# A change to a kernel

A Trainium2 kernel in raw Bass. Each change is traced through the code before it is run; then its result is given, and at the end why.

## The inputs

From the reference program:

~~~python
kernel_name = 'mk_sandwich_d1_jaxref_r8_4e9f6f'
~~~

The reference program's inputs, by name, type and shape:

~~~text
L0_attn_x: float32 [8, 256, 256]
L0_attn_w_down_q: float32 [192, 256]
L0_attn_b_down_q: float32 [192]
L0_attn_w_up_q: float32 [256, 192]
L0_attn_b_up_q: float32 [256]
L0_attn_w_down_kv: float32 [64, 256]
L0_attn_b_down_kv: float32 [64]
L0_attn_w_up_k: float32 [256, 64]
L0_attn_b_up_k: float32 [256]
L0_attn_w_up_v: float32 [256, 64]
L0_attn_b_up_v: float32 [256]
L0_attn_wq_r: float32 [256, 192]
L0_attn_bq_r: float32 [256]
L0_attn_wk_r: float32 [256, 64]
L0_attn_bk_r: float32 [256]
L0_attn_wo: float32 [256, 256]
L0_attn_bo: float32 [256]
L0_ffn_router_w: float32 [8, 256]
L0_ffn_gate_up_proj: float32 [8, 256, 1024]
L0_ffn_down_proj: float32 [8, 512, 256]
L0_ffn_shared_gate_w: float32 [256, 512]
L0_ffn_shared_up_w: float32 [256, 512]
L0_ffn_shared_down_w: float32 [512, 256]
~~~

## The kernel

This version passes the check below. Parts that the changes do not touch are left out, as marked.

~~~python
from contextlib import ExitStack
import numpy as np
import concourse.bass as bass
from concourse import mybir
ALU = mybir.AluOpType
ACT = mybir.ActivationFunctionType
AX = mybir.AxisListType.X
F32 = mybir.dt.float32
F32R = mybir.dt.float32r
BF16 = mybir.dt.bfloat16
F16 = mybir.dt.float16
I32 = mybir.dt.int32
U32 = mybir.dt.uint32
P = 128
B, S, D = 8, 256, 256
H, HD = 16, 16
DQ, DKV = 192, 64
T = B * S
E, FI = 8, 512
KT = D // P
FK = FI // P
NSLOT = T // P + E - 1
NRING = 4
NUSED = T // P
EPS = 1e-5
THETA = 10000.0
UH = 8
# ... lines 28 to 33 stand in the diff
VW = 3 * VC
PVW = 2 * VC
ROW = 772
REG = P + T
C_H, C_X, C_ID, C_Y = 0, D, 2 * D, 2 * D + 4
# ... lines 39 to 42 left out
def _cols(table, names):
    at = 0
    for name, n in names:
        table[name] = (at, at + n)
        at += n
    return at
# ... lines 49 to 54 left out
NG = _cols(G_COLS, [("g0", FI), ("g1", FI), ("u0", FI), ("u1", FI), ("d0", D), ("d1", D), ("d2", D), ("d3", D)])
K_COLS = {}
NK = _cols(K_COLS, [("tab", S), ("selq", P), ("selk", P), ("lt", P), ("ident", P), ("w8", E), ("ebase", E), ("e", E),
                    ("last", E),
                    ("slot", NSLOT), ("from", NSLOT), ("p", 1), ("tok", T // P)])
NKA = K_COLS["ident"][0]
B_COLS = {n: i for i, n in enumerate(["ct0", "ct1", "qa", "ka", "qb", "kb", "rqa", "rka", "rqb", "rkb", "t"])}
def rope_tables():
    exps = np.arange(0, D, 2, dtype=np.float32)
    tn = np.float32(1.0) / (np.float32(THETA) ** exps / np.float32(D))
    ang = np.outer(np.arange(S, dtype=np.float32), tn).astype(np.float32)
    cos, sin = np.cos(ang), np.sin(ang)
    turns = np.nonzero((cos != 1).any(0) | (sin != 0).any(0))[0]
    return cos, sin, 2 * (int(turns.max()) + 1)
# ... lines 69 to 79 stand in the diff
        self.parts.sort(key=lambda p: p[0])
    def advance(self, part):
# ... lines 82 to 84 left out
        except StopIteration:
            self.parts.remove(part)
    def run(self):
        while self.parts:
# ... lines 89 to 95 stand in the diff
                return
            first = min(t for t, _ in starts)
            self.advance(next(p for t, p in starts if t <= first + self.SLACK))
def flat(after):
    for t in after:
        if isinstance(t, list):
# ... lines 102 to 104 left out
class Queue:
    def __init__(self, sem, plan, latency):
        self.sem, self.plan, self.n, self.items, self.clock = sem, plan, 0, [], 0
        self.latency = latency
    def queue(self, fn, own, after, ns):
        self.items.append((fn, after, own, self.plan.slot))
        self.clock = max(self.clock, self.plan.ready(self, after)) + ns
    def __call__(self, fn, ns, *after):
        self.queue(fn, None, after, ns)
        self.n += 1
        self.plan.end[self.sem, self.n] = self.clock
        return (self.sem, self.n)
    def mark(self, fn, flag, ns, *after):
        self.queue(fn, flag, after, ns)
        flag.n += 1
        self.plan.end[flag.sem, flag.n] = self.clock
        return (flag.sem, flag.n)
    def dma(self, fn, slot, size, *after, ns=630):
        self.queue(fn, slot, after, ns)
        slot.n += 16
        self.plan.end[slot.sem, slot.n] = self.clock + 2000 + size / 200
        return (slot.sem, slot.n)
    def raw(self, fn, *after):
        self.queue(fn, False, after, 0)
    def run(self, eng, at=0, slot=NUSED, n=0, seen={}):
        seen = dict(seen)
        while at < len(self.items):
            if self.items[at][3] == slot:
                with eng.If_lt(self.used, slot + 1):
                    self.rest(eng, at, slot, n, dict(seen))
                with eng.Else():
                    self.run(eng, at, slot + 1, n, seen)
                return
            n += self.emit(eng, self.items[at], seen)
            at += 1
    def rest(self, eng, at, slot, n, seen):
# ... lines 141 to 149 left out
        for item in self.items[at:]:
            own = item[2]
            if item[3] is None or item[3] < slot:
                n += catch_up()
                n += self.emit(eng, item, seen)
            elif own is None or (own and own.by == 16):
                s, by = (self.sem, 1) if own is None else (own.sem, own.by)
                skipped[s] = by + (skipped[s] if s in skipped else 0)
        catch_up()
    def emit(self, eng, item, seen):
        fn, after, own, _ = item
# ... lines 161 to 165 left out
        if own is None:
# ... lines 167 to 169 left out
        return int(own is None)
class Slot:
    def __init__(self, sem, by=16):
        self.sem, self.by, self.n = sem, by, 0
# ... lines 174 to 182 stand in the diff
        self.idle.append((i, list(toks)))
def cols(a):
    return int(np.prod(a.shape[1:]))
def build(nc, x, wts, bcol, brow, shw, gate_up, down, cst, zrow, out):
    with ExitStack() as top:
        top.enter_context(nc.allow_low_precision("operands are split into exact parts"))
        _build(nc, top, x, wts, bcol, brow, shw, gate_up, down, cst, zrow, out)
def _build(nc, top, x, wts, bcol, brow, shw, gate_up, down, cst, zrow, out):
    def sem(name):
        return top.enter_context(nc.semaphore(name))
# ... lines 193 to 200 left out
    def sb_in(ctx, side=None):
        return lambda name, shape, dt: ctx.enter_context(nc.sbuf_tensor(name, shape, dt, side=side))
    psum = [top.enter_context(nc.psum_tensor(f"bank{i}", [P, 512], F32)) for i in range(8)]
# ... lines 204 to 227 left out
    def mms(o, pairs, *after):
        yield pe, after
        for i, (l, r) in enumerate(pairs):
            t = mm(o, l, r, i == 0, i == len(pairs) - 1, *(after if i == 0 else ()))
        return t
    def trs(pairs, *after):
        yield pe, after
        for n, (o, i) in enumerate(pairs):
# ... lines 236 to 238 left out
    def a_fn(o, i, func, *after, bias=None, scale=1.0):
        ns = 0.833 * cols(i) + 60 + 45 * (bias is not None) + 45 * (not isinstance(scale, float))
# ... lines 241 to 246 left out
    def tt(q, o, a, b, op, *after):
        yield q, after
        return q(lambda e: e.tensor_tensor(o, a, b, op),
                 1.04 * cols(o) + 65 if q is dve else 1.73 * cols(o) + 240, *after)
# ... lines 251 to 261 left out
    def red(o, i, op, *after):
        yield dve, after
        return dve(lambda e: e.tensor_reduce(o, i, AX, op), 1.04 * cols(i) + 65, *after)
# ... lines 265 to 276 left out
    done = {}
    def need(*keys):
        keys = [q for q in keys if not (isinstance(q, tuple) and q[0] not in ("stk_free", "nmp_free") and q[1] < 0)]
        while any(q not in done for q in keys):
            yield None
        return [done[q] for q in keys]
    def rsqrt(v, n, t, on_pool):
# ... lines 284 to 297 left out
        t0 = yield from need("half")
        yield pool, [t, t0]
        return y, pool(lambda e: e.tensor_tensor(y, a, mhalf[:, 0:n], ALU.pow), 290 + 170 * n, t, t0)
    def stats(rows, *after, on_pool=True):
        n = len(rows)
        mv = tiny(2 * n).rearrange("p (t c) -> p t c", t=n)
        ts_ = []
        for i in range(n):
            bn = tiny(6)
            yield dve, after
            t = dve(lambda e, bn=bn, i=i: e.bn_stats(bn, rows[i]), 335, *after)
            ts_.append((bn, t))
        for i, (bn, t) in enumerate(ts_):
            yield dve, [t]
            t = dve(lambda e, bn=bn, i=i: e.bn_aggr(mv[:, i, :], bn), 75, t)
        rs, t = yield from rsqrt(mv[:, :, 1], n, t, on_pool)
        return mv, rs, t
# ... lines 315 to 328 left out
    vr = sb("vr", [P, 2, H, HD], F32)
    nmp = [sb(f"nmp{i}", [P, 2, 32], F32R) for i in range(2)]
    nmt = [sb(f"nmt{i}", [P, 64], F32R) for i in range(2)]
    pf = Ring([sb(f"pf{i}", [P, 1024], F32) for i in range(NPF)])
    pq = Ring([(sb(f"ph{i}", [P, 1024], F16), sb(f"pl{i}", [P, 1024], F16)) for i in range(NPQ)])
    sums = Ring([sb(f"sums{i}", [P, 8 * VC + 8], F32) for i in range(2)])
# ... lines 335 to 337 left out
    tht = Ring([sb(f"tht{i}", [P, S], F32) for i in range(2)])
# ... lines 339 to 347 left out
    yb = sb("yb", [P, 2, D], F32)
    h2 = sb("h2", [P, 2, D], F32)
    wh = sb("wh", [P, NW], F32R)
    wl = sb("wl", [P, NW], F32R)
    rowo = sb("rowo", [P, D], F32R)
    ones128 = sb("ones128", [P, P], F32R)
    avg = [sb(f"av{i}", [P, 2, H, HD], F32) for i in range(2)]
# ... lines 355 to 360 left out
    bufs = {}
    for name, shape, dt in (("hT", [P, KT, P], F32R), ("hTl", [P, KT, P], F32R), ("aT", [P, FK, P], F32R),
                            ("aTl", [P, FK, P], F32R), ("th", [P, FI], F32)):
        bufs[name] = [sb(f"{name}{i}", shape, dt) for i in range(2)]
# ... lines 365 to 369 left out
    rows_y = sb("rows_y", [P, NSOON, D], F32)
# ... lines 371 to 375 left out
    def w(name, parts):
        a, b = W_COLS[name]
        return parts[:, a:b]
    def g(name, parts, m=None):
        a, b = G_COLS[name]
# ... lines 381 to 390 stand in the diff
    w_parts = [("dn", 0, a2), ("tv", a2, ar), ("up", ar, br), ("vo", br, NW)]
    brw = avg[0][:, :, :, :].rearrange("p t h d -> p (t h d)")
    def loads(b):
        free = yield from need(("x_free", b - 2))
        done["x", b] = yield from dma(xr[b % 2][:, :, :], xv[b], f"x{b % 2}", free)
        if b == 0:
            done["k"] = yield from dma(kc[:, :], cst[:, NKA:NK], "k")
            for i, (n, a, c) in enumerate(w_parts):
# ... lines 399 to 404 left out
    def zeros():
        toks = []
        for e_ in range(E):
            yield from need(("nm", e_ + ZERO_AT))
            toks.append((yield from dma(scr[REG * e_:REG * e_ + P, :], zrow.broadcast_to([P, ROW]), "zeros")))
        done["zeros"] = toks[-1]
    def fills():
        t = []
        done["wz"] = t = yield from fill(pool, wl[64:P, a2:b2].bitcast(F32), 0.0, t)
        done["half"] = t = yield from fill(pool, mhalf[:, :], -0.5, t)
# ... lines 415 to 417 left out
        done["o64"] = t = yield from fill(pool, ones128[:, :].bitcast(F32), 1.0, t)
# ... lines 419 to 421 left out
        for i in range(2):
            done["nmp_free", i - 2] = t = yield from fill(pool, nmp[i][:, :, :].bitcast(F32), 0.0, t)
            t = yield from fill(pool, vv[i][:, :, :, :], 0.0, t)
            t = yield from fill(pool, vv[i][:, :, :, HD:HD + 1], 1.0, t)
        done["vz"] = t
        t = yield from fill(pool, oneb[:, :], 1.0, t)
        t0 = yield from need("ka")
        done["lt"] = yield from cp(pool, ltb[:, :], k("lt"), t0, t)
    def row_biases():
        t = yield from need("rb", "rz")
        for a, c in ((rowv, slice(0, D)), (rowo, slice(D, 2 * D))):
# ... lines 433 to 435 left out
        done["rowb"] = t
# ... lines 437 to 453 left out
    def shared_weights():
        t = yield from need("s_dn", "s_tv", "s_up", "s_vo")
# ... lines 456 to 469 left out
    def proj1(b):
        xb = xr[b % 2]
        t, = yield from need(("x", b))
        mv, rs, t = yield from stats([xb[:, i, :] for i in range(2)], t)
        for i in range(2):
# ... lines 475 to 481 stand in the diff
        free = yield from need(("hT_free", b - 1))
        bv = bk[:, :].rearrange("p (k t) -> p k t", k=KT)
        t1 = yield from a_copy(hth[:, :, :], bv, t, free)
        t2 = yield from tt(dve, htl[:, :, :], bv, hth[:, :, :], ALU.subtract, t1, free)
# ... lines 486 to 492 stand in the diff
                                for kk in range(KT) for q, r in ((wh, hth), (wl, hth), (wh, htl))], t1, t2, fr, tw)
# ... lines 494 to 497 left out
        t1 = yield from a_fn(c0h[:, :], p0, ACT.Identity, t, tw, free, bias=b0)
        t1 = yield from a_fn(q2[0:64, :], p1[0:64, :], ACT.Identity, t, tw, free, bias=b1[0:64, :])
        t1 = yield from a_fn(kv2[0:64, :], p1[64:128, :], ACT.Identity, t, tw, free, bias=b1[64:128, :])
        t2 = yield from stt(dve, c0l[:, :], p0, b0, c0h[:, :], ALU.add, ALU.subtract, t1, free)
        t2 = yield from stt(dve, q2[64:128, :], p1[0:64, :], b1[0:64, :], q2[0:64, :], ALU.add, ALU.subtract, t1, free)
        t2 = yield from stt(dve, kv2[64:128, :], p1[64:128, :], b1[64:128, :], kv2[0:64, :], ALU.add, ALU.subtract,
                            t1, free)
        gb.give(i_, t2)
# ... lines 506 to 510 left out
    def k_pairs(b, n):
        kv2 = ct[b % 2][3]
# ... lines 513 to 519 stand in the diff
        gb.give(i_, done["rot", b])
    def up(b, half):
# ... lines 522 to 528 stand in the diff
            done["um_free", b] = t
        else:
            done["ct_qk", b] = t
        free = yield from need(("qk_free", u - 2))
        for i in range(2):
            t1 = yield from a_fn(qk[half][:, 2 * i, :], bk[:, i * S:(i + 1) * S], ACT.Identity, t, free, t0,
                                 bias=bq[:, 2 * half + i:2 * half + i + 1])
        for i in range(2):
            t2 = yield from stt(dve, qk[half][:, 2 * i + 1, :], bk[:, i * S:(i + 1) * S],
                                bq[:, 2 * half + i:2 * half + i + 1], qk[half][:, 2 * i, :], ALU.add, ALU.subtract, t1, free)
        gb.give(i_, t2)
        free = yield from need(("stk_free", u - NSTK))
        toks = []
        for j, parts in enumerate((slice(0, 4, 2), slice(0, 4, 3), slice(1, 3))):
            toks.append((yield from dma(stk[u % NSTK][HD * j:HD * (j + 1), :, :, :].bitcast(F32),
                                        qk[half][:, parts, :].bitcast(F32), f"stk{u % NSTK}", t2 if j else t1, free)))
# ... lines 545 to 551 stand in the diff
                               [(kv2[:, i * P:(i + 1) * P], w("v2", wh)),
                                (kv2[:, i * P:(i + 1) * P], w("v2", wl)), (ones128[:, :], rowv[:, :])], t0, fr)
# ... lines 554 to 556 left out
        free = yield from need(("v_free", b - 2), ("vr_free", b - 1))
        p = bk[:, :].rearrange("p (t h d) -> p t h d", t=2, h=H)
        t1 = yield from a_copy(v[:, :, :, 0:HD], p, t, free)
        t2 = yield from tt(dve, vr[:, :, :, :], p, v[:, :, :, 0:HD], ALU.subtract, t1, free)
        gb.give(i_, t2)
        t1 = yield from a_copy(v[:, :, :, VC:VC + HD], vr[:, :, :, :], t2)
        t3 = yield from tt(pool, v[:, :, :, 2 * VC:2 * VC + HD], vr[:, :, :, :], v[:, :, :, VC:VC + HD], ALU.subtract, t1)
        done["vr_free", b] = done["v", b] = t3
    def scores(u):
        mx = tiny(16).rearrange("p (t h) -> p t h", t=2)
        q, kk = (stk[u % NSTK][:, :, i, :] for i in range(2))
# ... lines 568 to 574 stand in the diff
                t = mm(bk[:, j * S:(j + 1) * S], q[0:KS, h, i:S:2], kk[0:KS, h, :], True, True, ts_, fr)
            t = yield from red(mx[:, i, 2 * hp:2 * hp + 2], bk[:, :].rearrange("p (j s) -> p j s", j=2), ALU.max, t)
            s_banks.give(i_, t)
            toks.append(t)
        for hp in range(UH // 2):
            for i in range(2):
                plan.add(u, pair(hp, i))
        while len(toks) < UH:
# ... lines 583 to 585 left out
        t1 = yield from ts(dve, m0, mx.rearrange("p t h -> p (t h)"), -1.0, float(60 * np.log(2.0)), ALU.mult, ALU.add,
                           toks)
        free = yield from need(("nmp_free", u - 2))
        mv = m0.rearrange("p (t h) -> p t h", t=2)
        t1 = yield from cp(dve, nm[:, :, 0:UH], mv, t1, free)
        t1 = yield from tt(dve, nm[:, :, UH:2 * UH], mv, nm[:, :, 0:UH], ALU.subtract, t1)
        free = yield from need(("nm", u - 2))
# ... lines 593 to 597 left out
        for j in range(4):
            t_n = yield from dma(dst[:, :, j, :], nmt[u % 2][32 * j:32 * j + 2 * UH, :].bitcast(F32), f"nm{u % 2}", t)
        done["nm", u] = t_n
    def attend(u):
        b, half = divmod(u, 2)
        q, kk = (stk[u % NSTK][:, :, i, :] for i in range(2))
        tn, = yield from need(("nm", u))
        rank = u + 1
        got = {}
# ... lines 607 to 617 stand in the diff
                       tn, fr)
            if h == UH - 1:
                done["stk_free", u] = t
            at = slice(h % 2 * 512, (h % 2 + 1) * 512)
            t0 = yield from a_fn(pb[:, at], bk[:, :], ACT.Exp, t, fp, scale=0.25)
            t1 = yield from a_fn(hb[:, at], bk[:, :], ACT.Exp, t, fq, scale=0.25)
            st_banks.give(i_, t1)
            toks.append([t0, t1])
            if len(toks) < 2:
                return
            t2 = yield from tt(dve if (u, h // 2) in HEADS_DVE else pool, lb[:, :], pb[:, :], hb[:, :], ALU.subtract, toks,
                               fq)
            pf.give(ip, t2)
            for j in range(2):
                at = slice(j * 512, (j + 1) * 512)
                got[h // 2 * 2 + j] = ipq, hb[:, at], lb[:, at], toks, t2
# ... lines 634 to 650 stand in the diff
                        mm(bk[:, at + VC:at + PVW], ch, v[:, c, hh, 2 * VC:VW], False, False)
                        t = mm(bk[:, at:at + PVW], cl, v[:, c, hh, 0:PVW], False, c == 1)
# ... lines 653 to 674 stand in the diff
        av = avg[b % 2][:, :, :, :].rearrange("p t h d -> p t (h d)")
        pb = pay[b % 2]
# ... lines 677 to 684 stand in the diff
        bv = bk[:, :].rearrange("p (k t) -> p k t", k=KT)
        free = yield from need(("at_free", b - 1))
# ... lines 687 to 693 stand in the diff
                               [(l[:, kk, c], w(f"wo{kk}", q)) for kk in range(KT)
# ... lines 695 to 701 stand in the diff
        for i in range(2):
# ... lines 703 to 710 stand in the diff
                               ALU.mult, t, free)
        done["h2", b] = t1
# ... lines 713 to 719 stand in the diff
        bv = bk[:, :].rearrange("p (k t) -> p k t", k=KT)
        free = yield from need(("h2t_free", b - 2))
        t1 = yield from a_copy(hh[:, :, :], bv, t_tr, free)
# ... lines 723 to 729 stand in the diff
                               [(l[:, kk, c], w(f"r{kk}", q)) for kk in range(KT)
                                for l, q in ((hh, wh), (hh, wl), (hl, wh))], t1, t2, fr)
        lg = tiny(2 * E)
        t = yield from cp(dve, lg, bk[:, 0:2 * E], t)
        gb.give(i_, t)
        lg = lg.rearrange("p (t e) -> p t e", t=2)
        m = tiny(2)
        t = yield from red(m, lg, ALU.max, t)
# ... lines 738 to 740 left out
        t = yield from tt(dve, key, lg, m.unsqueeze(2).broadcast_to([P, 2, E]), ALU.is_ge, t)
        t = yield from tt(dve, key, key, k("w8").unsqueeze(1).broadcast_to([P, 2, E]), ALU.mult, t)
        t = yield from red(m2, key, ALU.max, t)
        ob = ohb[b % 2]
        free = yield from need(("oh_free", b - 2))
# ... lines 746 to 752 stand in the diff
                tm = mm(bk[:, o * E:(o + 1) * E], l[:, :], ob[:, i, :], n == 0, n == len(prs) - 1, t, tl, fr)
        v = tiny(2 * E).rearrange("p (t e) -> p t e", t=2)
        c2 = tiny(E)
        t2 = yield from tt(dve, c2, bk[:, 2 * E:3 * E], cnt[b - 1], ALU.add, tm, tc)
        t1 = yield from tt(dve, v, bk[:, 0:2 * E].rearrange("p (t e) -> p t e", t=2),
                           cnt[b - 1].unsqueeze(1).broadcast_to([P, 2, E]), ALU.add, tm, tc)
        gb.give(i_, t1)
        cnt[b], done["cnt", b] = c2, t2
        t1 = yield from tt(dve, v, v, ob[:, :, :], ALU.mult, t1)
        done["oh_free", b] = [tm, t1]
        df, di = tiny(2), tiny(2).bitcast(U32)
        t1 = yield from red(df, v, ALU.add, t1)
        dest[b] = di
        done["dest", b] = yield from cp(dve, di, df, t1)
    def scaled(b, m, t):
        pb = pay[b % 2]
# ... lines 769 to 772 left out
        free = yield from need("payz", ("pay_free", b - 2))
        for i in range(2):
            yield pool, [t, free]
            t1 = pool(lambda e, i=i: e.tensor_scalar(pb[:, i, C_H:C_H + D], h2[:, i, :], sc[:, i:i + 1], 1.0, ALU.mult,
                                                     ALU.mult), 350, t, free)
        for i in range(2):
            t1 = yield from cp(pool, pb[:, i, C_ID:C_ID + 1], k("tok")[:, 2 * b + i:2 * b + i + 1], free)
        done["h2_free", b] = done["pay", b] = t1
    def shared(b):
        hh, hl = h2th[b % 2], h2tl[b % 2]
        t0 = yield from need(("h2t", b), "sw")
# ... lines 784 to 797 stand in the diff
            t = yield from stt(dve, th, th, 0.5, bk[:, S:2 * S], ALU.mult, ALU.mult, t)
            gb.give(i_, t)
            free = yield from need(("ac_free", b - 1))
            t1 = yield from a_copy(ach[:, m, :], th, t, free)
            t2 = yield from tt(pool, acl[:, m, :], th, ach[:, m, :], ALU.subtract, t1, free)
            tht.give(ith, t2)
            got.append([t1, t2])
        for m in range(FK):
# ... lines 806 to 812 stand in the diff
                               [(l[:, m, c], g(f"d{m}", q)) for m in range(FK)
                                for l, q in ((ach, sgh), (ach, sgl), (acl, sgh))], got, fr)
        done["ac_free", b] = t
        pb = pay[b % 2]
        free = yield from need("payz", ("pay_free", b - 2))
        if b >= B - 2:
            free = yield from need(("sent", b))
# ... lines 820 to 828 stand in the diff
        yield from send("sent_y", b, t, td)
    def send(key, b, *after):
        toks = []
        for i in range(2):
            yield pool, after
            toks.append(pool.dma(lambda e, i=i: e.indirect_dma_start(
                scr, bass.IndirectOffsetOnAxis(dest[b][:, i:i + 1], 0), pay[b % 2][:, i, :], None),
                slot(f"{key}{b % 2}{i}"), 4 * P * ROW, *after, ns=1040))
        done[key, b] = toks
        if key == "sent_y":
            done["pay_free", b] = toks
    def send_first(b):
        td = yield from need(("dest", b), ("pay", b), ("x1", b), ("pay_free", b - 2))
# ... lines 842 to 849 left out
    def order():
        t0 = yield from need(("cnt", B - 3), "k")
        v, key, d = (tiny(E) for _ in range(3))
        m, m2 = tiny(1), tiny(1)
        tab["swap"], tab["perm"], tab["base"] = tiny(E), tiny(E).bitcast(I32), tiny(E)
        t = yield from tt(dve, v, cnt[B - 3], k("ebase"), ALU.subtract, t0)
        t = yield from red(m, v, ALU.max, t)
        t = yield from ts(dve, key, v, m, None, ALU.is_ge, None, t)
        t = yield from tt(dve, key, key, k("w8"), ALU.mult, t)
        t = yield from red(m2, key, ALU.max, t)
        t = yield from ts(dve, key, key, m2, None, ALU.is_equal, None, t)
        t = yield from tt(dve, tab["swap"], k("last"), key, ALU.subtract, t)
        t = yield from ts(dve, m2, m2, -1.0, float(E - NRING + 1), ALU.mult, ALU.add, t)
        t = yield from stt(dve, d, tab["swap"], m2, k("e"), ALU.mult, ALU.add, t)
        done["base"] = yield from ts(dve, tab["base"], d, float(REG), None, ALU.mult, None, t)
        done["perm"] = yield from cp(dve, tab["perm"], d, t)
    def ids(q, n0, n1):
        got = []
        def fn(e):
            rs = [e.alloc_register(f"expert{i}") for i in range(n0, n1)]
            e.load(rs, tab["perm"][0:1, n0:n1])
            got.extend(e.snap(r, donate=True, min_val=0, max_val=E - 1) for r in rs)
        q.raw(fn, done["perm"])
        return got
    def load_expert(q, reg, j, *after):
# ... lines 875 to 880 left out
            return e.dma_start(dst, wv[:, bass.ds(reg(), 1), j, :].rearrange("p a n -> p (a n)"))
        yield q, after
# ... lines 883 to 889 stand in the diff
        exq["hi"] = sb("exh", [P, NRING, 3072], F32R)
        exq["lo"] = sb("exl", [P, NRING, 3072], F32R)
# ... lines 892 to 895 left out
    def first_split(e_, reg, free):
        q = FE_ENG[e_]
# ... lines 898 to 901 left out
        for j in range(PIECES):
            for c in range(0, 1024, 512):
# ... lines 904 to 906 left out
                if j == PIECES - 1 and c == 512:
                    yield q, [t1]
                    t2 = q.mark(lambda e, lo=lo, raw=raw, hi=hi: e.tensor_tensor(lo, raw, hi, ALU.subtract),
                                     s_exp, 600 if q is dve else 1113, t1, free)
# ... lines 911 to 913 left out
    def tables():
        t0 = yield from need(("cnt", B - 1), "k", "base", "perm")
        bc8 = lambda a: a.unsqueeze(1).broadcast_to([P, NSLOT, E])
        ns, up, of, end = tiny(E), tiny(E).bitcast(I32), tiny(E), tiny(E)
# ... lines 918 to 920 left out
        t1 = yield from tt(dve, ns, cnt[B - 1], k("ebase"), ALU.subtract, t0)
        t2 = yield from tt(dve, of, ns, tab["swap"], ALU.mult, t1, t0)
        dif = tiny(1)
        t2 = yield from red(dif, of, ALU.add, t2)
        t2 = yield from ts(dve, of, tab["swap"], dif, None, ALU.mult, None, t2)
        t1 = yield from tt(dve, ns, ns, of, ALU.subtract, t2)
        t2 = yield from ts(dve, up, ns, float(P - 1), None, ALU.add, None, t1)
        t2 = yield from ts(dve, up, up, 7, None, ALU.logical_shift_right, None, t2)
        t = yield from ts(dve, cum[0][:, 4:4 + E], up, 1.0, None, ALU.max, None, t, t2)
        for i, sh in enumerate((1, 2, 4)):
# ... lines 931 to 934 left out
        slot8 = k("slot").unsqueeze(2).broadcast_to([P, NSLOT, E])
        t1 = yield from tt(dve, end, ns, tab["base"], ALU.add, t1)
        t4 = yield from stt(dve, of, cx, float(-P), tab["base"], ALU.mult, ALU.add, t)
        t1 = yield from tt(dve, ge, slot8, bc8(cu), ALU.is_ge, t)
        t2 = yield from tt(dve, gx, slot8, bc8(cx), ALU.is_ge, t)
        es, at, to, inv = (tiny(NSLOT) for _ in range(4))
        t2 = yield from tt(dve, gx[:, :, 0:E - 1], gx[:, :, 0:E - 1], ge[:, :, 0:E - 1], ALU.subtract, t2, t1)
        t3 = yield from tt(dve, pr, gx, bc8(of), ALU.mult, t2, t4)
        t3 = yield from red(at, pr, ALU.add, t3)
        t4 = yield from tt(dve, gx, gx, bc8(end), ALU.mult, t3)
        t4 = yield from red(to, gx, ALU.add, t4)
        t3 = yield from tt(dve, at, at, k("from"), ALU.add, t3)
        start = tiny(NSLOT).bitcast(I32)
        tab["start"], tab["inv"] = start, inv
        tab["t_start"] = yield from tt(dve, start, at, to, ALU.min, t3, t4)
        done["starts"] = tab["t_start"]
        ring, ex, ends = (tiny(NSLOT).bitcast(I32) for _ in range(3))
        t1 = yield from red(es, ge[:, :, 0:E - 1], ALU.add, t1)
        t5 = yield from cp(dve, ex, es, t1)
        t6 = yield from ts(dve, ring, ex, NRING - 1, None, ALU.bitwise_and, None, t5)
        t7 = yield from cp(dve, ends[:, 0:E], cu, t)
        tab["ring"], tab["expert"], tab["ends"] = ring, ex, ends
        tab["t_regs"] = [t5, t6, t7]
        t4 = yield from tt(dve, at, at, to, ALU.subtract, t4)
        t4 = yield from ts(dve, at, at, 0.0, None, ALU.max, None, t4)
        tab["t_inv"] = yield from ts(dve, inv, at, k("p"), None, ALU.is_gt, None, t4)
        done["tables"] = tab["t_inv"]
    def sorted_rows():
        yield from need("starts", "tables")
# ... lines 964 to 972 stand in the diff
                q.used = e.alloc_register("used")
                e.load([q.used], tab["ends"][0:1, E - 1:E])
# ... lines 975 to 983 left out
        for s in range(0, NUSED, 4):
            plan.add(35 + s, finish(list(range(s, s + 4))))
# ... lines 986 to 998 left out
        t = yield from need(*[("sent_y", b) for b in (B - 2, B - 1)], ("ys", B - 1))
# ... lines 1000 to 1040 left out
    def put(s):
# ... lines 1042 to 1044 left out
        oi = tab["out", s]
        yield pool, [t]
# ... lines 1047 to 1052 stand in the diff
        t, = yield from need(("row", s))
# ... lines 1054 to 1060 stand in the diff
        bv = bk[:, 0:D].rearrange("p (k t) -> p k t", k=KT)
        t1 = yield from a_copy(hT[:, :, :], bv, t, free, soon_free)
        t2 = yield from tt(dve, hTl[:, :, :], bv, hT[:, :, :], ALU.subtract, t1, free, soon_free)
        done["T_free", s] = t2
        done["T", s] = t
# ... lines 1066 to 1072 stand in the diff
                regs[s] = ex, e.value_load(tab["ring"][0:1, s:s + 1], min_val=0, max_val=NRING - 1)
            if s < NSLOT:
# ... lines 1075 to 1082 left out
        for j in range(2):
            bk = psum[2 * (s % 2) + j]
            prods = [(l, q, kk) for kk in range(KT) for l, q in ((hT, "hi"), (hT, "lo"), (hTl, "hi"))]
            for n, (l, q, kk) in enumerate(prods):
                fn = lambda e, l=l, q=q, kk=kk, j=j, bk=bk, n=n, last=n == len(prods) - 1: e.matmul(
                    bk[:, :], l[:, kk, :], weight(q, 1024 * kk + 512 * j, 512), start=n == 0, stop=last)
# ... lines 1089 to 1095 left out
        free = yield from need(("th_free", s - 2))
        pg, pu = psum[2 * (s % 2)], psum[2 * (s % 2) + 1]
        o = th[:, :]
        t = yield from a_fn(o, pg[:, :], ACT.Tanh, t_gu[0], free, soon_free, scale=0.5)
        t = yield from stt(dve, o, o, 1.0, pg[:, :], ALU.add, ALU.mult, t)
        t = yield from stt(dve, o, o, 0.5, pu[:, :], ALU.mult, ALU.mult, t, t_gu[1])
        done["gu_free", s] = t
# ... lines 1103 to 1109 stand in the diff
        bv = bk5[:, :].rearrange("p (k t) -> p k t", k=FK)
        t1 = yield from a_copy(aT[:, :, :], bv, t, free, soon_free)
        t2 = yield from tt(dve, aTl[:, :, :], bv, aT[:, :, :], ALU.subtract, t1, free, soon_free)
        done["A_free", s] = t2
        if s + 2 < NSLOT:
# ... lines 1115 to 1121 stand in the diff
        for n, (l, q, m) in enumerate(prods):
            last = n == len(prods) - 1
            fn = lambda e, l=l, q=q, m=m, n=n, last=last: e.matmul(
                bk[:, 0:D], l[:, m, :], weight(q, 2048 + D * m, D), start=n == 0, stop=last)
            t = pe.mark(fn, s_slot, 107) if last else pe(fn, 107, t1, t2, free)
        done["aT_free", s] = t
        y = row(s, C_Y, D)
        ty = yield from need(("row_y", s))
        done["y", s] = yield from tt(dve, y, bk[:, 0:D], y, ALU.add, t, ty)
    def finish(group):
        t = yield from need(*[("y", s) for s in group])
        on_pool = group[0] >= NUSED + NRING - 1
        if on_pool:
            yield from need("split")
        mv, rs, t = yield from stats([row(s, C_Y, D) for s in group], t, on_pool=on_pool)
        n = len(group)
        nm = tiny(n)
        t = yield from stt(dve, nm, mv[:, :, 0], -1.0, rs, ALU.mult, ALU.mult, t)
        oi = tiny(n).bitcast(U32)
        for i, s in enumerate(group):
            xs, y = row(s, C_X, D), row(s, C_Y, D)
            t1 = yield from a_fn(xs, xs, ACT.Identity, t, done["row", s], bias=nm[:, i:i + 1])
            t2 = yield from stt(dve, xs, y, rs[:, i:i + 1], xs, ALU.mult, ALU.add, t1)
            t3 = yield from stt(dve, oi[:, i:i + 1], tab["inv"][:, s:s + 1], BIG, row(s, C_ID, 1), ALU.mult,
# ... lines 1146 to 1155 stand in the diff
    plan.add(-3, row_biases())
    for b in range(B):
# ... lines 1158 to 1169 left out
        if b >= B - 2:
# ... lines 1171 to 1199 left out
def layout(x):
# ... lines 1201 to 1206 left out
    def turned(a, at):
        o = np.zeros((a.shape[0], P), f)
        o[:, at:at + nrot] = a[:, :nrot]
        o[:, at + 32:at + 32 + nrot] = a[:, part]
# ... lines 1211 to 1229 left out
    for at, n in ((0, "bq_r"), (64, "bk_r")):
# ... lines 1231 to 1244 left out
    for at in (0, 64):
# ... lines 1246 to 1248 left out
    for n, at in (("selq", 0), ("selk", 64)):
# ... lines 1250 to 1277 left out
~~~

## The check

Each version is built for the chip and then run in the instruction-level simulator with its race detector on. The run must end, and the outputs must be finite and agree with the reference within bounds. A version can fail by a data race, a semaphore race, a deadlock, NaN or inf, wrong values, a read of memory that it has not written, or a refusal by the build. The simulator fills memory that was never written with NaN and refuses most reads of bytes that still belong to an earlier tile.

## Change 1, to the kernel above

~~~diff
--- before.py
+++ after.py
@@ -28,6 +28,7 @@
 UNITS = B * 2
 NSTK = 3
 NPF, NPQ = 2, 3
+GROUP = 2
 NSMALL = 2432
 KS = 112
 VC = HD + 1
@@ -69,11 +70,17 @@
 NROT = rope_tables()[2]
 PERM = [np.array([HD * (UH * half + h) + d for d in range(HD) for h in range(UH)]) for half in range(2)]
 class Plan:
-    SLACK = 60
+    SLACK = 0
     def __init__(self):
         self.end, self.parts, self.n, self.slot = {}, [], 0, None
     def ready(self, queue, after):
         return max((self.end[t] for t in flat(after)), default=-queue.latency) + queue.latency
+    def start(self, queue, after, ring=None):
+        if ring is not None:
+            if not ring.idle:
+                return None
+            after = [list(after), ring.idle[0][1]]
+        return max(queue.clock, self.ready(queue, after))
     def add(self, rank, gen, slot=None):
         self.parts.append([(rank, self.n), gen, None, slot])
         self.n += 1
@@ -89,7 +96,8 @@
             for p in list(self.parts):
                 if p[2] is None:
                     self.advance(p)
-            starts = [(max(p[2][0].clock, self.ready(*p[2])), p) for p in self.parts if p[2] is not None]
+            starts = [(self.start(*p[2]), p) for p in self.parts if p[2] is not None]
+            starts = [(t, p) for t, p in starts if t is not None]
             if not starts:
                 if self.parts:
                     raise RuntimeError("parts wait for each other")
@@ -174,9 +182,8 @@
 class Ring:
     def __init__(self, bufs):
         self.bufs, self.idle = list(bufs), [(i, []) for i in range(len(bufs))]
-    def take(self):
-        while not self.idle:
-            yield None
+    def take(self, queue, *after):
+        yield queue, after, self
         i, toks = self.idle.pop(0)
         return i, self.bufs[i], toks
     def give(self, i, *toks):
@@ -381,10 +388,7 @@
         if m is not None:
             a, b = a + P * m, a + P * (m + 1)
         return parts[:, a:b]
-    s_banks = Ring(psum[0:2])
-    st_banks = Ring(psum[2:4])
-    pv_banks = Ring(psum[4:5])
-    gb = Ring(psum[5:8])
+    s_banks = st_banks = pv_banks = gb = Ring(psum)
     xv = x.rearrange("(b t p) d -> b p t d", t=2, p=P)
     a2, b2 = W_COLS["tq2"][0], W_COLS["kb2"][1]
     ar, br = W_COLS["qa2"][0], W_COLS["qb"][1]
@@ -475,7 +479,7 @@
             t_h = yield from ts(LN_ENG, xb[:, i, :], xb[:, i, :], mv[:, i, 0:1], rs[:, i:i + 1], ALU.subtract,
                                 ALU.mult, t)
         tk = yield from need("k")
-        i_, bk, fr = yield from gb.take()
+        i_, bk, fr = yield from gb.take(pe, t_h, tk)
         t = yield from trs([(bk[:, kk * S + i * P:kk * S + (i + 1) * P], xb[:, i, kk * P:(kk + 1) * P])
                             for kk in range(KT) for i in range(2)], t_h, fr, tk)
         done["x_free", b] = t
@@ -486,7 +490,7 @@
         gb.give(i_, t2)
         tw = yield from need("s_dn", "b")
         free = yield from need(("ct_free", b - 2))
-        i_, bk, fr = yield from gb.take()
+        i_, bk, fr = yield from gb.take(pe, t1, t2, free, tw)
         for m in range(2):
             t = yield from mms(bk[:, m * S:(m + 1) * S],
                                [(w(f"dn{kk}", q)[:, m * P:(m + 1) * P], r[:, kk, :])
@@ -513,7 +517,7 @@
         return [(w(n + "2", wh), kv2[:, :]), (w(n + "2", wl), kv2[:, :])]
     def turned(b):
         t0 = yield from need(("ct", b), ("um_free", b - 1), "ka", "s_dn", "s_tv")
-        i_, bk, fr = yield from gb.take()
+        i_, bk, fr = yield from gb.take(pe, t0)
         t = yield from mms(bk[:, 0:S], q_pairs(b, "tq") + k_pairs(b, "tk"), t0, fr)
         bi = bc[:, B_COLS["t"]:B_COLS["t"] + 1]
         done["rot", b] = yield from stt(dve, um[:, :], bk[:, 0:S], bi, k("tab"), ALU.add, ALU.mult, t, t0)
@@ -522,7 +526,7 @@
         u = 2 * b + half
         n = "ab"[half]
         t0 = yield from need(("ct", b), "s_up", "bq", *([("rot", b)] if half == 0 else []))
-        i_, bk, fr = yield from gb.take()
+        i_, bk, fr = yield from gb.take(pe, t0)
         t = yield from mms(bk[:, 0:S], q_pairs(b, "q" + n) + ([(k("selq"), um[:, :])] if half == 0 else []), t0, fr)
         t = yield from mms(bk[:, S:2 * S], k_pairs(b, "k" + n) + ([(k("selk"), um[:, :])] if half == 0 else []), t0, fr)
         if half == 0:
@@ -545,7 +549,7 @@
         done["qk_free", u] = done["stk", u] = toks[-1]
     def values(b):
         t0 = yield from need(("ct", b), "s_tv", "rowb", "o64", "vz")
-        i_, bk, fr = yield from gb.take()
+        i_, bk, fr = yield from gb.take(pe, t0)
         kv2 = ct[b % 2][3]
         for i in range(2):
             t = yield from mms(bk[:, i * D:(i + 1) * D],
@@ -568,7 +572,7 @@
         ts_, = yield from need(("stk", u))
         toks = []
         def pair(hp, i):
-            i_, bk, fr = yield from s_banks.take()
+            i_, bk, fr = yield from s_banks.take(pe, ts_)
             yield pe, [ts_, fr]
             for j in range(2):
                 h = 2 * hp + j
@@ -607,11 +611,11 @@
         pairs = {}
         def head(h):
             if h % 2 == 0:
-                pairs[h // 2] = (yield from pq.take()), (yield from pf.take()), []
+                pairs[h // 2] = (yield from pq.take(pe, tn)), (yield from pf.take(pe, tn)), []
             while h // 2 not in pairs:
                 yield None
             (ipq, (hb, lb), fq), (ip, pb, fp), toks = pairs[h // 2]
-            i_, bk, fr = yield from st_banks.take()
+            i_, bk, fr = yield from st_banks.take(pe, tn)
             yield pe, [tn, fr]
             for c in range(2):
                 t = mm(bk[:, c * S:(c + 1) * S], kk[:, h, c * P:(c + 1) * P], q[:, h, :], True, True,
@@ -634,17 +638,15 @@
         def products(h0):
             v, av = vv[b % 2], avg[b % 2]
             tv = yield from need(("v", b), ("av_free", b - 2), "rowb")
-            while h0 not in got:
+            while any(h not in got for h in range(h0, h0 + GROUP)):
                 yield None
-            i_, bk, fr = yield from pv_banks.take()
-            for h in range(h0, h0 + 4):
-                while h not in got:
-                    yield None
+            i_, bk, fr = yield from pv_banks.take(pe, *[list(got[h][3:]) for h in range(h0, h0 + GROUP)], tv)
+            for h in range(h0, h0 + GROUP):
                 ipq, hi, lo, t_hi, t_lo = got[h]
                 hh = UH * half + h
                 yield pe, [t_hi, t_lo, tv, fr]
                 for i in range(2):
-                    at = (i * 4 + h % 4) * PVW
+                    at = (i * GROUP + h % GROUP) * PVW
                     for c in range(2):
                         ch, cl = (a[:, c * S + i * P:c * S + (i + 1) * P] for a in (hi, lo))
                         mm(bk[:, at:at + PVW], ch, v[:, c, hh, 0:PVW], c == 0, False, t_hi, t_lo, tv, fr)
@@ -653,22 +655,22 @@
                 if h % 2:
                     pq.give(ipq, t)
             done["pv", u, h0] = t
-            isn, buf, fs = yield from sums.take()
-            sm, rc = buf[:, 0:8 * VC].rearrange("p (g c) -> p g c", c=VC), buf[:, 8 * VC:8 * VC + 8]
-            t = yield from red(sm, bk[:, 0:8 * PVW].rearrange("p (g s c) -> p g c s", g=8, s=2), ALU.add, t, fs)
+            isn, buf, fs = yield from sums.take(dve, t)
+            sm, rc = buf[:, 0:2 * GROUP * VC].rearrange("p (g c) -> p g c", c=VC), buf[:, 8 * VC:8 * VC + 2 * GROUP]
+            t = yield from red(sm, bk[:, 0:2 * GROUP * PVW].rearrange("p (g s c) -> p g c s", s=2, c=VC), ALU.add, t, fs)
             pv_banks.give(i_, t)
             t1 = yield from recip(rc, sm[:, :, HD], t)
             hh = UH * half + h0
-            t1 = yield from tt(dve, av[:, :, hh:hh + 4, :], sm[:, :, 0:HD].rearrange("p (t h) d -> p t h d", t=2),
-                               rc.rearrange("p (t h) -> p t h", t=2).unsqueeze(3).broadcast_to([P, 2, 4, HD]),
+            t1 = yield from tt(dve, av[:, :, hh:hh + GROUP, :], sm[:, :, 0:HD].rearrange("p (t h) d -> p t h d", t=2),
+                               rc.rearrange("p (t h) -> p t h", t=2).unsqueeze(3).broadcast_to([P, 2, GROUP, HD]),
                                ALU.mult, t1, tv)
             sums.give(isn, t1)
             done["av", u, h0] = t1
-            if half == 1 and h0 == 4:
+            if half == 1 and h0 == UH - GROUP:
                 done["v_free", b] = done["pv", u, h0]
         for h in range(UH):
             plan.add(rank, head(h))
-        for h0 in (0, 4):
+        for h0 in range(0, UH, GROUP):
             plan.add(rank, products(h0))
     cnt, dest = {-1: k("ebase")}, {}
     def project(b):
@@ -677,8 +679,8 @@
         xs = pb[:, :, C_X:C_X + D]
         free = yield from need("payz", ("pay_free", b - 2))
         t_xr = yield from dma(xs, xv[b], f"xr{b % 2}", free)
-        t = yield from need(*[("av", u, h0) for u in (2 * b, 2 * b + 1) for h0 in (0, 4)], "s_vo", "rowb", "o64")
-        i_, bk, fr = yield from gb.take()
+        t = yield from need(*[("av", u, h0) for u in (2 * b, 2 * b + 1) for h0 in range(0, UH, GROUP)], "s_vo", "rowb", "o64")
+        i_, bk, fr = yield from gb.take(pe, t)
         t = yield from trs([(bk[:, kk * S + i * P:kk * S + (i + 1) * P], av[:, i, kk * P:(kk + 1) * P])
                             for kk in range(KT) for i in range(2)], t, fr)
         done["av_free", b] = t
@@ -687,7 +689,7 @@
         t1 = yield from a_copy(ath[:, :, :], bv, t, free)
         t2 = yield from tt(dve, atl[:, :, :], bv, ath[:, :, :], ALU.subtract, t1, free)
         gb.give(i_, t2)
-        i_, bk, fr = yield from gb.take()
+        i_, bk, fr = yield from gb.take(pe, t1, t2)
         for i in range(2):
             c = slice(i * P, (i + 1) * P)
             t = yield from mms(bk[:, i * D:(i + 1) * D],
@@ -695,7 +697,8 @@
                                 for l, q in ((ath, wh), (ath, wl), (atl, wh))] + [(ones128[:, :], rowo[:, :])],
                                t1, t2, fr)
         done["at_free", b] = t
-        mv, rs, t = yield from stats([bk[:, i * D:(i + 1) * D] for i in range(2)], t)
+        last = b == B - 1
+        mv, rs, t = yield from stats([bk[:, i * D:(i + 1) * D] for i in range(2)], t, on_pool=not last)
         nm = tiny(2)
         t = yield from stt(dve, nm, mv[:, :, 0], -1.0, rs, ALU.mult, ALU.mult, t)
         free = yield from need(("x1", b - 1))
@@ -703,8 +706,8 @@
             t1 = yield from a_fn(yb[:, i, :], bk[:, i * D:(i + 1) * D], ACT.Identity, t, free, bias=nm[:, i:i + 1],
                                  scale=rs[:, i:i + 1])
         gb.give(i_, t1)
-        done["x1", b] = t2 = yield from tt(X1_ENG, xs, yb[:, :, :], xs, ALU.add, t1, t_xr)
-        mv, rs, t = yield from stats([pb[:, i, C_X:C_X + D] for i in range(2)], t2)
+        done["x1", b] = t2 = yield from tt(dve if last else pool, xs, yb[:, :, :], xs, ALU.add, t1, t_xr)
+        mv, rs, t = yield from stats([pb[:, i, C_X:C_X + D] for i in range(2)], t2, on_pool=not last)
         free = yield from need(("h2_free", b - 1))
         for i in range(2):
             t1 = yield from ts(LN_ENG, h2[:, i, :], pb[:, i, C_X:C_X + D], mv[:, i, 0:1], rs[:, i:i + 1], ALU.subtract,
@@ -713,7 +716,7 @@
     def route(b):
         pb = pay[b % 2]
         t, = yield from need(("h2", b))
-        i_, bk, fr = yield from gb.take()
+        i_, bk, fr = yield from gb.take(pe, t)
         t_tr = yield from trs([(bk[:, kk * S + i * P:kk * S + (i + 1) * P], h2[:, i, kk * P:(kk + 1) * P])
                                for kk in range(KT) for i in range(2)], t, fr)
         hh, hl = h2th[b % 2], h2tl[b % 2]
@@ -723,7 +726,7 @@
         t2 = yield from tt(dve, hl[:, :, :], bv, hh[:, :, :], ALU.subtract, t1, free)
         gb.give(i_, t2)
         done["h2t", b] = [t1, t2]
-        i_, bk, fr = yield from gb.take()
+        i_, bk, fr = yield from gb.take(pe, t1, t2)
         for i in range(2):
             c = slice(i * P, (i + 1) * P)
             t = yield from mms(bk[:, i * E:(i + 1) * E],
@@ -746,7 +749,7 @@
         t = yield from tt(dve, ob[:, :, :], key, m2.unsqueeze(2).broadcast_to([P, 2, E]), ALU.is_equal, t, free)
         tl = yield from need("lt")
         tc = yield from need(("cnt", b - 1))
-        i_, bk, fr = yield from gb.take()
+        i_, bk, fr = yield from gb.take(pe, t, tl)
         yield pe, [t, tl, fr]
         for o, prs in ((0, [(ltb, 0)]), (1, [(ltb, 1), (oneb, 0)]), (2, [(oneb, 0), (oneb, 1)])):
             for n, (l, i) in enumerate(prs):
@@ -784,14 +787,16 @@
         rank = 2 * b + 5
         got = []
         def tile(m):
-            i_, bk, fr = yield from gb.take()
+            if b == B - 1 and m >= TILES_FIRST:
+                yield from need(("cnt", b))
+            i_, bk, fr = yield from gb.take(pe, t0)
             for j, n in enumerate("gu"):
                 t = yield from mms(bk[:, j * S:(j + 1) * S],
                                    [(g(f"{n}{kk}", q, m), r[:, kk, :]) for kk in range(KT)
                                     for q, r in ((sgh, hh), (sgl, hh), (sgh, hl))], t0, fr)
             if m == FK - 1:
                 done["h2t_free", b] = t
-            ith, th, ft = yield from tht.take()
+            ith, th, ft = yield from tht.take(act, t)
             th = th[:, :]
             t = yield from a_fn(th, bk[:, 0:S], ACT.Tanh, t, ft, scale=0.5)
             t = yield from stt(dve, th, th, 1.0, bk[:, 0:S], ALU.add, ALU.mult, t)
@@ -806,7 +811,7 @@
             plan.add(rank, tile(m))
         while len(got) < FK:
             yield None
-        i_, bk, fr = yield from gb.take()
+        i_, bk, fr = yield from gb.take(pe, got)
         for i in range(2):
             c = slice(i * P, (i + 1) * P)
             t = yield from mms(bk[:, i * D:(i + 1) * D],
@@ -820,9 +825,6 @@
         t = yield from a_copy(pb[:, :, C_Y:C_Y + D], bk[:, :].rearrange("p (t d) -> p t d", t=2), t, free)
         gb.give(i_, t)
         done["ys", b] = t
-        if b == B - 1:
-            for i, toks in gb.idle:
-                done["bank", 5 + i] = toks
         td = yield from need(("dest", b), ("pay", b))
         if b >= B - 2:
             td = yield from need(("sent", b), "rows_soon")
@@ -883,7 +885,7 @@
         return q.dma(fn, slot(("ex" if q is sp else "ex_pool") + str(j)), 4 * P * 1024, *after,
                      ns=630 if q is sp else 1040)
     def first_experts():
-        free = yield from need(*[("pv", UNITS - 1, h) for h in (0, 4)], ("av", UNITS - 1, 4), "perm")
+        free = yield from need(*[(n, UNITS - 1, h) for n in ("pv", "av") for h in range(0, UH, GROUP)], "perm")
         early.close()
         sb = sb_in(top)
         exq["stg"] = sb("stg", [P, PIECES, 1024], F32)
@@ -964,9 +966,6 @@
         first = yield from need(*[("sent_y", b) for b in range(B - 2)], *[("sent", b) for b in (B - 2, B - 1)],
                                   ("dest", B - 1), "zeros")
         done["soon"] = first
-        for ring, base in ((s_banks, 0), (st_banks, 2), (pv_banks, 4)):
-            for i, toks in ring.idle:
-                done["bank", base + i] = toks
         plan.add(100, later_experts())
         def used(q):
             def fn(e):
@@ -1047,6 +1046,14 @@
         done["out", s] = pool.dma(lambda e, s=s, oi=oi: e.indirect_dma_start(
             outv, bass.IndirectOffsetOnAxis(oi, 0), row(s, C_X, D), None,
             bounds_check=T - 1, oob_is_err=False), slot(f"out{s}"), 4 * P * D, t, ns=1040)
+    def claim(n):
+        while True:
+            for ring in (s_banks, st_banks, pv_banks, gb):
+                for at, (i, toks) in enumerate(ring.idle):
+                    if ring.bufs[i] is psum[n]:
+                        del ring.idle[at]
+                        return toks
+            yield None
     def a_slot(s):
         hT, hTl, aT, aTl, th = (bufs[n][s % 2] for n in ("hT", "hTl", "aT", "aTl", "th"))
         soon_free = done["soon"]
@@ -1054,7 +1061,7 @@
         free = yield from need(("T_free", s - 1), ("hT_free", s - 2))
         yield from need(("GU", s - 1))
         if s == 0:
-            free = yield from need(("bank", 4))
+            free = yield from claim(4)
         bk = psum[4]
         t = yield from trs([(bk[:, kk * P:(kk + 1) * P], row(s, C_H + kk * P, P))
                             for kk in range(KT)], t, free)
@@ -1066,7 +1073,7 @@
         free = yield from need(("gu_free", s - 2), ("y", s - 3))
         yield from need(("A", s - 1))
         if s < 2:
-            free = yield from need(("bank", 2 * s), ("bank", 2 * s + 1))
+            free = [(yield from claim(2 * s)), (yield from claim(2 * s + 1))]
         def load(s):
             def fn(e):
                 ex = e.value_load(tab["expert"][0:1, s:s + 1], min_val=0, max_val=E - 1)
@@ -1103,7 +1110,7 @@
         free = yield from need(("A_free", s - 1), ("aT_free", s - 2))
         yield from need(("aT_free", s - 1))
         if s == 0:
-            free = yield from need(("bank", 5))
+            free = yield from claim(5)
         bk5 = psum[5]
         t = yield from trs([(bk5[:, m * P:(m + 1) * P], th[:, m * P:(m + 1) * P]) for m in range(FK)], t, free)
         done["th_free", s] = done["A", s] = t
@@ -1115,7 +1122,7 @@
             yield from need(("T", s + 2))
         free = yield from need(("y", s - 2))
         if s < 2:
-            free = yield from need(("bank", 6 + s))
+            free = yield from claim(6 + s)
         bk = psum[6 + s % 2]
         yield pe, [t1, t2, free]
         prods = [(l, q, m) for m in range(FK) for l, q in ((aT, "hi"), (aT, "lo"), (aTl, "hi"))]
@@ -1146,10 +1153,11 @@
                                 ALU.add, tab["t_inv"], done["row", s])
             tab["out", s] = oi[:, i:i + 1]
             done["end", s] = [t2, t3]
+    TILES_FIRST = 1
     ZERO_AT, SW_AT = 4, ("stk", 0)
     FE_RANK = (17, 19, 21, 23)
     HEADS_DVE = [(15, h) for h in (1, 3)]
-    LN_ENG, X1_ENG, FE_ENG = dve, pool, (pool, pool, pool, dve)
+    LN_ENG, FE_ENG = dve, (pool, pool, pool, dve)
     plan.add(-3, weights())
     plan.add(2, zeros())
     plan.add(-3, fills())
~~~

### Trace

1. Hunks in order.
- `GROUP = 2` is new.
- `SLACK` 60 to 0; `Plan.start` and `run` skip a part whose ring is empty.
- `Ring.take(queue, *after)` yields `(queue, after, ring)`, then pops.
- The four bank rings become one `Ring(psum)` over banks 0 to 7.
- `take` in `proj1`, `turned`, `up`, `values`, `pair`, `head`, `project`, `route`, `shared` gains planning arguments.
- `products`: groups of 2 heads; offset `at`, `sm`, `rc`, `av` slices, key `v_free`.
- `project`: `av` keys; `on_pool=not last`; `x1` add on `dve` for b = 7.
- `tile(m)`: waits for `("cnt", 7)` when m ≥ 1.
- The two blocks that set `done["bank", ...]` are removed.
- `first_experts`: waits on all `pv` and `av` keys of unit 15.
- `claim(n)` is new and replaces `need(("bank", n))` for banks 0 to 7.
- `TILES_FIRST = 1`; `X1_ENG` is removed.

2. Can `take` pop an empty ring? `starts` is computed after the sweep over parts with `p[2] is None`, and one part is then advanced, so the ring is as `start` saw it. The `take` arguments only steer timing. Semaphore waits still come from `fr`, `fp`, `fq`, `fs`, `ft`, which every printed first writer passes on.

3. Are banks handed over safely? `pair` gives on its `red`. `head` gives on `t1`, the second Exp on ACT; ScalarE's queue is strict FIFO and both reads precede the token. `products` gives on `red`. `route` gives on the later DVE read `t1`. `up` gives on `t2`, which waits for `t1`. Each taker's first matmul waits on `fr`, so a bank may pass between roles.

4. `products` indices. VC = 17, PVW = 34. `at = (i*2 + h%2)*34` gives 0 and 68 for even h, 34 and 102 for odd h; the last column is 135, inside 512. The reduce views 136 columns as g = 4, s = 2, c = 17. `sm` is `buf[:, 0:68]`, 4 × 17, and `rc` is `buf[:, 136:140]` in a 144-column buffer. g = i*2 + h matches `"p (t h) d"` with t = 2. `av[:, :, hh:hh+2]` covers heads 0–1 at u even, h0 = 0, and 14–15 at half = 1, h0 = 6.

5. Do the written-bits survive? The Trainium skill, "PSUM — Partial Sum Buffer", states that a first matmul clears the bits of the whole bank and leaves the data. Each (h, i) group runs c = 0 and c = 1 in a row after `yield pe`, so it is complete before the next `c == 0` start. Its first matmul covers all 34 columns. Stale data from another role lies beyond column 135 and is not read.

6. Can planning stall on `pq` (3) and `pf` (2)? `head(0)` and `head(2)` hold `pq` while waiting for `pf`; `pf` returns at `pf.give(ip, t2)` once both heads of a pair have run. `products` now takes a bank only after both heads are in `got`, and returns `pq` at odd h. Parts that hold a bank while waiting (such as `up` on `qk_free`, `values` on `v_free`, `project` on `x1`) wait for earlier work. Eight holders would be needed to starve that work; the printed lines allow it only with a large run-ahead, which `ct_free`, `um_free` and `hT_free` bound.

7. `v_free` is set from the group h0 = 6. Is it the last PE reader of `vv[b % 2]`? Groups are independent parts. `pq` and `pf` are taken by heads in rank order when ready times tie, but group 4 could be planned after group 6, or half 0 after half 1. With equal `pe` starts, `next(...)` picks the lowest (rank, n), so group 4 comes first unless its `lb` subtraction is much later. For u ≠ 15 both subtractions are on Pool in pair order. For u = 15 `HEADS_DVE` can swap the groups, but `("v_free", 7)` has no reader, since `values(9)` does not exist. The risk stays small and schedule-bound.

8. `early.close()` frees SBUF for `stg`, `exh`, `exl`. The `need` now lists `pv` and `av` for h = 0, 2, 4, 6 of unit 15, which covers a swap among those groups. The late `shared(7)` is no hazard if its buffers are outside `early`; that allocation is left out.

9. `tile(m)` for b = 7, m = 1..3 waits for `("cnt", 7)` before taking a bank. `route(7)` sets it after `h2t`, `oh_free` 5, `lt` and `cnt` 6, none of which depends on `shared(7)`. `h2t_free` from m = 3 still follows m = 0 on PE. No cycle arises.

10. `on_pool=False` in `project(7)`: the lines of `rsqrt` for that branch are left out; `finish` reaches the same branch. The DVE `x1` add has `yb` and `xs` in SBUF, both from partition 0, fp32, and waits on `t1` and `t_xr`. Readers of `("x1", 7)` take the token, whatever its engine. `X1_ENG` has no other printed use.

11. Removed waits. The old keys for banks 5 to 7 were set after `gb.give` in `shared(7)`, and those for banks 0 to 4 after `first`. `claim(n)` now loops until bank n is idle, removes it, and returns its tokens. All four names are one ring, and the return follows the single `del`. A claimed bank cannot be taken again, and a bank in use is waited for.

12. Can claims starve `shared(7)`? `first` needs only `sent` for b = 6, 7, so `a_slot(0)` may start while `shared(7)` is open. Slot 0 claims 4, then 0 and 1, then 5, then 6. Slot 1 claims 2, 3 and 7. Bank 5 is claimed after `("A", -1)`-style keys only, bank 6 after `("T", 2)`, and bank 7 after `("aT_free", 0)` and `("T", 3)`. The claim order is therefore 4, 0, 1, then 5, 2, 3, 6, 7, each behind planned PE work.

13. Does the final take `gb.take(pe, got)` of `shared(7)` come in time? `sorted_rows` also needs `tables` and the scatter DMAs, each planned at 2000 ns plus size/200 (about 2000 ns), then row loads. The three delayed tiles start at `("cnt", 7)`, before `dest`. Line 999 ties further rows to `sent_y` and `("ys", 7)`, and `done["y", s]` needs `("row_y", s)`; slot 0 sets `aT_free` before that. Bank 7 is claimed only after a full slot-0 chain and four transposes, far later than three tiles and one projection. An all-claimed ring would raise "parts wait for each other", but the planned times do not lead there.

14. Does early expert work cross the runtime branches? Items with `plan.slot` ≥ NUSED may be skipped, with the increments of the queue's own semaphore and of its DMAs caught up; claims occur at s = 0, 1, below 16, and the tokens they return come from parts without a slot, so these are always produced. The body of `catch_up` is left out.

15. The new schedule moves waits but each wait on a token is for an instruction already queued, so these waits alone cannot close a cycle. Orders that held only through the old separate rings, in left-out lines, cannot be checked.

16. Weighing. No certain fault appears. Possible ones are a reuse race exposed by the new order (step 7) and a planning stall (steps 6, 13). The riskiest new access is the expert phase's first write to a bank from the common ring, closed by `del ring.idle[at]` with `return toks` feeding `free`. The forecast is a pass.

Verdict before the run: it passes the check (chance of passing: 66 in 100).

### Result

The version failed with a data race.

~~~text
RaceCondition: Single-core race (core 0)
WRITE(stk1) without proper synchronization with prior op READ(stk1) which is PE instruction #1522, but this WRITE is only synchronized with PE instructions through #1520. The current op is SDMA packets on HWDGE queue of SP (qSPDynamicHW) engines 0,1,2,3,4,5,6,7,8,9,10,11,12,13,14,15 (#98 on engine 0).
Prior Instruction I-7835 :  PE Matmult out=[dt.float32@bank3_set+256:[[512, 128], [1, 256]]] in=[dt.float32r@stk1_set+3072:[[4096, 128], [1, 256]], dt.float32r@stk1_set+3456:[[4096, 128], [1, 128]]] start_tensor_calc=True stop_tensor_calc=True tile_size=(128, 128) tile_position=(0, 0)  update:S[done_pe]++1
Current Instruction I-198 :  SP DMACopy wait:S[done_pe]>=1520 out=[dt.float32@stk1_set:[[4096, 16], [256, 16], [1, 256]]] in=[dt.float32@qk0_set:[[1024, 128], [512, 2], [1, 256]]] queue=qSPDynamicHW mode=Copy oob_is_err=True cce_op=AluOpType.bypass single_packet=False ant_dge_precooked=False  update:S[dma_stk1]+=16
~~~

## Trying a fix

The prior operation, PE #1522, reads `stk1` at 3072 and 3456. One head spans 512 elements, so this is head 6, c = 1. The SP DMA of `up` writes that buffer after `done_pe>=1520`: `done["stk_free", u]` comes from head 7, evidently planned before head 6. `take` pops `idle[0]`, then `yield pe, [tn, fr]` waits for that bank. In the common ring, head 7's next bank may be ready sooner, and `SLACK = 0` lets it pass. The merged `Ring(psum)` thus breaks the assumption that the highest index is last. The repair must publish after all eight heads; reordering them would constrain the new planning. The same slip stands in `v_free`, `h2t_free` and `ct_qk`, set by the last group, tile or half.

~~~diff
--- before.py
+++ after.py
@@ -533,4 +533,6 @@
             done["um_free", b] = t
         else:
+            done["ct_half", b] = t
+        if ("um_free", b) in done and ("ct_half", b) in done:
             done["ct_qk", b] = t
         free = yield from need(("qk_free", u - 2))
@@ -610,4 +612,5 @@
         got = {}
         pairs = {}
+        reads = []
         def head(h):
             if h % 2 == 0:
@@ -621,5 +624,6 @@
                 t = mm(bk[:, c * S:(c + 1) * S], kk[:, h, c * P:(c + 1) * P], q[:, h, :], True, True,
                        tn, fr)
-            if h == UH - 1:
+            reads.append(t)
+            if len(reads) == UH:
                 done["stk_free", u] = t
             at = slice(h % 2 * 512, (h % 2 + 1) * 512)
@@ -667,6 +671,7 @@
             sums.give(isn, t1)
             done["av", u, h0] = t1
-            if half == 1 and h0 == UH - GROUP:
-                done["v_free", b] = done["pv", u, h0]
+            pvs = [("pv", n, j) for n in (2 * b, 2 * b + 1) for j in range(0, UH, GROUP)]
+            if all(q_ in done for q_ in pvs):
+                done["v_free", b] = [done[q_] for q_ in pvs]
         for h in range(UH):
             plan.add(rank, head(h))
@@ -787,4 +792,5 @@
         rank = 2 * b + 5
         got = []
+        reads = []
         def tile(m):
             if b == B - 1 and m >= TILES_FIRST:
@@ -795,5 +801,6 @@
                                    [(g(f"{n}{kk}", q, m), r[:, kk, :]) for kk in range(KT)
                                     for q, r in ((sgh, hh), (sgl, hh), (sgh, hl))], t0, fr)
-            if m == FK - 1:
+            reads.append(t)
+            if len(reads) == FK:
                 done["h2t_free", b] = t
             ith, th, ft = yield from tht.take(act, t)
~~~

Each head appends its token right after its matmuls, with no `yield` between, so the eighth token is the latest on PE and covers head 6. The tiles and halves follow the same rule, and `v_free` carries all eight `pv` tokens. No buffer or semaphore is added. Later publication can shift the plan, so a stall or another order-dependent race may show, and the left-out readers of `ct_qk` cannot be checked. These risks are moderate. Chance of passing: 77 in 100.

The patched version passed the check.

The pass confirms that releasing `stk` after all eight heads cures the reported race; the patched version was not run on a chip. The common ring, the groups of two and `SLACK = 0` stay. The `v_free`, `h2t_free` and `ct_qk` hunks were not tested alone. `h2t_free` still counts tiles only, although `route`'s logits matmuls also read `hh` and `hl`; there `dest` and `pay_free` supply the order.

## Why change 1 failed

The rule comes from the Trainium skill, "TensorE: Matmul & The Clock Gate": matmuls complete in program order, so a PE token covers the matmuls issued before it and none issued later. Unless something else supplies the order for a reader, a buffer's release must therefore rest on a token that covers every reader, such as that of the last reader issued, or on the tokens of all readers, not on the highest index.

Before the change only `head` gave to `st_banks`, always on an ACT token, so banks became ready in ring order and a unit's last head was issued last. The common ring mixes tokens of ACT and DVE, which ended that protection. On a chip the DMA could overwrite `stk1` under head 6's reads.

The trace in hindsight. No step visited `done["stk_free", u] = t`, printed in `head`. Step 7 asked the right question, "Is it the last PE reader", but only of `v_free`, and relied on "With equal `pe` starts, `next(...)` picks the lowest (rank, n)". Starts were assumed equal except for a late `lb` subtraction. `after = [list(after), ring.idle[0][1]]` shows that they also depend on the bank's tokens.

Step 2, "The `take` arguments only steer timing", passed over the fact that planned timing fixes PE program order. Step 3 checked the handover of the banks only. Step 9, "`h2t_free` from m = 3 still follows m = 0 on PE", took the same order for granted, and of the other tiles it named only m = 0; the printed lines do not force that order in the common ring. Step 15 placed orders held by the old rings "in left-out lines"; this one was printed. Step 16 named the expert phase's first write to a bank as the riskiest new access; the fault was the DMA write to `stk` in `up`.

The patched version also closes the `v_free` risk of step 7, though no run showed a race there. The stalls of steps 6 and 13 did not occur in its run.

To carry over. When a change merges buffer rings or alters a planner's tie-breaking, list every release token taken from one chosen part, such as `h == UH - 1`, and check that this token still covers the reads of every other part, in whichever order the planner issues the parts.
